# Starting the first attention loads and the first scores before stage 1 has drained: part stores and stack loads on the sync queue, PE waits ahead of stage 2, and the first maxes on the vector engine

A Trainium2 kernel in raw Bass, reviewed for correctness before it was run.

## The reference

~~~python
import numpy as np
import jax
import jax.numpy as jnp
def _softmax(x, axis=-1):
    return jax.nn.softmax(x, axis=axis)
def _gelu(x):
    return jax.nn.gelu(x, approximate=True)
def _silu(x):
    return jax.nn.silu(x)
def _sigmoid(x):
    return jax.nn.sigmoid(x)
def _layernorm(x, axis=-1, eps=1e-05):
    m = jnp.mean(x, axis=axis, keepdims=True)
    v = jnp.var(x, axis=axis, keepdims=True)
    return (x - m) / jnp.sqrt(v + eps)
def _scatter_add(tgt, idx, src, axis=0):
    return tgt.at[idx].add(src)
def _segment_sum(src, seg, n):
    return jax.ops.segment_sum(src, seg, n)
kernel_name = 'mk_flamingo_gated_d1_seqx_r8_dca19f'
def setup_inputs(seed: int=0):
    np.random.seed(seed)
    _w = jnp.asarray
    def _rec_inputs():
        import jax
        import jax.numpy as jnp
        _rk = jax.random.key(seed)
        x = -0.0002928 + 1 * jax.random.normal(jax.random.fold_in(_rk, 1), (32, 128, 128), jnp.float32)
        _lenS = 128 - jax.random.randint(jax.random.fold_in(_rk, 7), (32,), 0, max(1, 128 // 4) + 1, jnp.int32)
        _lenS2 = 128 - jax.random.randint(jax.random.fold_in(_rk, 8), (32,), 0, max(1, 128 // 4) + 1, jnp.int32)
        _ctx_1024P = jax.random.normal(jax.random.fold_in(_rk, 11), (32, 16, 128), jnp.float32)
        _ctx_1024c = jax.random.dirichlet(jax.random.fold_in(_rk, 511), 0.3 * jnp.ones((16,), jnp.float32), (32, 128))
        _ctx_1024t = jnp.einsum('bsk,bkd->bsd', _ctx_1024c, _ctx_1024P)
        _ctx_1024t = _ctx_1024t * jax.lax.rsqrt(jnp.mean(jnp.square(_ctx_1024t)) + 1e-12) * 0.953939
        ctx_1024 = -1.39393e-06 + 0.999914 * (_ctx_1024t + 0.3 * jax.random.normal(jax.random.fold_in(_rk, 611), (32, 128, 128), jnp.float32))
        _g = jax.random.normal(jax.random.fold_in(_rk, 9001), (2, 1), jnp.float32)
        _g = jnp.sign(_g) * jnp.maximum(jnp.abs(_g), 1.0) + (_g == 0) * 1.0
        g_xattn = _g[0]
        g_ffn = _g[1]
        return (x, ctx_1024, g_xattn, g_ffn)
    x, ctx_1024, g_xattn, g_ffn = _rec_inputs()
    def _L0_xattn_setup():
        import jax, jax.numpy as jnp
        import numpy as np
        import math
        N_HEAD = 16
        key = jax.random.key(seed)
        ks = jax.random.split(key, 11)
        B, T, D = (2, 256, 128)
        s = 0.02
        return {'q': jax.random.normal(ks[0], (B, T, D), jnp.float32), 'k': jax.random.normal(ks[1], (B, T, D), jnp.float32), 'v': jax.random.normal(ks[2], (B, T, D), jnp.float32), 'Wq': jax.random.normal(ks[3], (D, D), jnp.float32) * s, 'bq': jax.random.normal(ks[4], (D,), jnp.float32) * s, 'Wk': jax.random.normal(ks[5], (D, D), jnp.float32) * s, 'bk': jax.random.normal(ks[6], (D,), jnp.float32) * s, 'Wv': jax.random.normal(ks[7], (D, D), jnp.float32) * s, 'bv': jax.random.normal(ks[8], (D,), jnp.float32) * s, 'Wc': jax.random.normal(ks[9], (D, D), jnp.float32) * s, 'bc': jax.random.normal(ks[10], (D,), jnp.float32) * s}
    _L0_xattn_all = _L0_xattn_setup()
    _L0_xattn_in = {k: v for k, v in _L0_xattn_all.items() if k in ('Wq', 'bq', 'Wk', 'bk', 'Wv', 'bv', 'Wc', 'bc')}
    del _L0_xattn_all
    def _L0_ffn_setup():
        import jax, jax.numpy as jnp
        import numpy as np
        import math
        BETA = 0.9
        THRESHOLD = 1.0
        NUM_STEPS = 5
        ALPHA = 2.0
        @jax.custom_vjp
        def spike_fn(u):
            return (u > 0).astype(u.dtype)
        def _spike_fwd(u):
            return (spike_fn(u), u)
        def _spike_bwd(u, g):
            s = jnp.pi / 2.0 * ALPHA * u
            return (g * (ALPHA / 2.0) / (1.0 + s * s),)
        spike_fn.defvjp(_spike_fwd, _spike_bwd)
        key = jax.random.key(seed)
        k1, k2, k3 = jax.random.split(key, 3)
        n_embd = 128
        x = jax.random.normal(k1, (4, 256, n_embd), dtype=jnp.float32)
        W_fc = jax.random.normal(k2, (4 * n_embd, n_embd), dtype=jnp.float32) / math.sqrt(n_embd)
        W_proj = jax.random.normal(k3, (n_embd, 4 * n_embd), dtype=jnp.float32) / math.sqrt(4 * n_embd)
        return {'x': x, 'W_fc': W_fc, 'W_proj': W_proj}
    _L0_ffn_all = _L0_ffn_setup()
    _L0_ffn_in = {k: v for k, v in _L0_ffn_all.items() if k in ('W_fc', 'W_proj')}
    del _L0_ffn_all
    return {'x': x, 'ctx_1024': ctx_1024, 'g_xattn': g_xattn, 'g_ffn': g_ffn, 'L0_xattn_Wq': _L0_xattn_in['Wq'], 'L0_xattn_bq': _L0_xattn_in['bq'], 'L0_xattn_Wk': _L0_xattn_in['Wk'], 'L0_xattn_bk': _L0_xattn_in['bk'], 'L0_xattn_Wv': _L0_xattn_in['Wv'], 'L0_xattn_bv': _L0_xattn_in['bv'], 'L0_xattn_Wc': _L0_xattn_in['Wc'], 'L0_xattn_bc': _L0_xattn_in['bc'], 'L0_ffn_W_fc': _L0_ffn_in['W_fc'], 'L0_ffn_W_proj': _L0_ffn_in['W_proj']}
def reference(x, ctx_1024, g_xattn, g_ffn, L0_xattn_Wq, L0_xattn_bq, L0_xattn_Wk, L0_xattn_bk, L0_xattn_Wv, L0_xattn_bv, L0_xattn_Wc, L0_xattn_bc, L0_ffn_W_fc, L0_ffn_W_proj):
    import jax
    import jax.numpy as jnp
    def _L0_xattn_ref(q, k, v, Wq, bq, Wk, bk, Wv, bv, Wc, bc):
        import jax, jax.numpy as jnp
        import numpy as np
        import math
        N_HEAD = 16
        B, T, D = q.shape
        H = N_HEAD
        nd = D // H
        def proj(x, W, b):
            y = x @ W.T + b
            return y.reshape(B, T, H, nd).transpose(0, 2, 1, 3)
        qh = proj(q, Wq, bq)
        kh = proj(k, Wk, bk)
        vh = proj(v, Wv, bv)
        z = jnp.einsum('bhqd,bhkd->bhqk', qh, kh) / math.sqrt(nd)
        mask = jnp.tril(jnp.ones((T, T), dtype=bool))
        z = jnp.where(mask, z, -jnp.inf)
        attn = jax.nn.softmax(z, axis=-2)
        out = jnp.einsum('bhqk,bhkd->bhqd', attn, vh)
        out = out.transpose(0, 2, 1, 3).reshape(B, T, D)
        return out @ Wc.T + bc
    def _L0_ffn_ref(x, W_fc, W_proj):
        import jax, jax.numpy as jnp
        import numpy as np
        import math
        BETA = 0.9
        THRESHOLD = 1.0
        NUM_STEPS = 5
        ALPHA = 2.0
        @jax.custom_vjp
        def spike_fn(u):
            return (u > 0).astype(u.dtype)
        def _spike_fwd(u):
            return (spike_fn(u), u)
        def _spike_bwd(u, g):
            s = jnp.pi / 2.0 * ALPHA * u
            return (g * (ALPHA / 2.0) / (1.0 + s * s),)
        spike_fn.defvjp(_spike_fwd, _spike_bwd)
        h = jnp.square(jax.nn.relu(jnp.einsum('bsd,fd->bsf', x, W_fc)))
        y = jnp.einsum('bsf,df->bsd', h, W_proj)
        def step(mem, _):
            reset = jax.lax.stop_gradient(spike_fn(mem - THRESHOLD))
            mem_new = BETA * mem + y - reset * THRESHOLD
            spk = spike_fn(mem_new - THRESHOLD)
            return (mem_new, spk)
        mem0 = jnp.zeros_like(y)
        _, spks = jax.lax.scan(step, mem0, None, length=NUM_STEPS)
        return jnp.sum(spks, axis=0) / NUM_STEPS
    x = x + jnp.tanh(g_xattn[0]) * _L0_xattn_ref(_layernorm(x, axis=-1), ctx_1024, ctx_1024, L0_xattn_Wq, L0_xattn_bq, L0_xattn_Wk, L0_xattn_bk, L0_xattn_Wv, L0_xattn_bv, L0_xattn_Wc, L0_xattn_bc)
    x = x + jnp.tanh(g_ffn[0]) * _L0_ffn_ref(_layernorm(x, axis=-1), L0_ffn_W_fc, L0_ffn_W_proj)
    return x
_drawn_inputs = setup_inputs
def setup_inputs(seed=0):
    import zlib
    import numpy as np
    out = dict(_drawn_inputs(seed))
    spreads = {}
    factors = {'L0_xattn_Wq': 8.0,
     'L0_xattn_bq': 64.0,
     'L0_xattn_Wk': 8.0,
     'L0_xattn_bk': 26.482,
     'L0_xattn_bv': 4.925}
    for name, (base, spread) in spreads.items():
        noise = np.random.default_rng([zlib.crc32(name.encode()), seed]).standard_normal(out[name].shape)
        drawn = base * np.exp(spread * noise) if base else spread * noise
        out[name] = jnp.asarray(drawn.astype(out[name].dtype))
    for name, factor in factors.items():
        out[name] = (out[name] * factor).astype(out[name].dtype)
    return out
~~~

## The kernel before

This version passed the check below.

~~~python
from contextlib import ExitStack
import concourse.bass as bass
from concourse import mybir
ALU = mybir.AluOpType
ACT = mybir.ActivationFunctionType
AX_X = mybir.AxisListType.X
F32 = mybir.dt.float32
BF16 = mybir.dt.bfloat16
B = 32
T = 128
D = 128
H = 16
ND = D // H
FF = 4 * D
EPS = 1e-5
SCALE = float(ND) ** -0.5
MASKED = -1e30
BETA = 0.9
THRESHOLD = 1.0
STEPS = 5
PG = 4
NPG = B // PG
G = 2
NG = B // G
U = 4
J = H // U
PARTS = 3
TURN = PARTS * ND
ROWS = 96
STACK_INC = 16 * 2 * PARTS
SPIKE_OPS = 1 + 2 * (STEPS - 1)
VP = T + ND
assert PARTS * TURN <= ROWS
def gated_block_kernel(nc, x, ctxT, w_qkv, vectors, w_late, out):
    with ExitStack() as ctx:
        def sb(name, shape, dt=F32):
            return ctx.enter_context(nc.sbuf_tensor(name, shape, dt))
        def pb(name):
            return ctx.enter_context(nc.psum_tensor(name, [128, 512], F32))
        def sem(name):
            return ctx.enter_context(nc.semaphore(name))
        qkv_sb = sb("qkv_sb", [D, 3 * D + 2])
        wk, wq, wv = (qkv_sb[:, i * D:(i + 1) * D] for i in range(3))
        bk_col, bq_col = (qkv_sb[:, 3 * D + i:3 * D + i + 1] for i in range(2))
        late_sb = sb("late_sb", [128, D + FF + FF])
        wc, wfc = late_sb[:, 0:D], late_sb[:, D:D + FF]
        wproj = late_sb[:, D + FF:].rearrange("p (c d) -> p c d", d=D)
        vectors_sb = sb("vectors_sb", [128, 2 * D + 2])
        bv_row, bc_row, gates = vectors_sb[:, 0:D], vectors_sb[:, D:2 * D], vectors_sb[:, 2 * D:]
        bq_scaled = sb("bq_scaled", [D, 1])
        tanh_gates = sb("tanh_gates", [128, 2])
        spike_gain = sb("spike_gain", [128, 1])
        ident = sb("ident", [128, 128])
        ident_bf = sb("ident_bf", [128, 128], BF16)
        mask = sb("mask", [T, J * T], BF16)
        minus_half = sb("minus_half", [128, PG])
        eps = sb("eps", [128, PG])
        zero_col = sb("zero_col", [128, 1])
        idle = sb("idle", [128, 1])
        x_all = sb("x_all", [T, B, D])
        v_all = sb("v_all", [T, B, D])
        ctx_t = sb("ctx_t", [D, 2, PG * T])
        stats1 = sb("stats1", [T, PG, 6])
        moments1 = sb("moments1", [T, PG, 2])
        var_eps1 = sb("var_eps1", [T, PG])
        rstd1 = sb("rstd1", [T, PG])
        xn1 = sb("xn1", [T, PG, D])
        xn1_t = sb("xn1_t", [D, PG * T])
        q_parts = sb("q_parts", [D, PARTS, B * T], BF16)
        k_parts = sb("k_parts", [D, PARTS, B * T], BF16)
        q_full = sb("q_full", [D, 2, PG * T])
        k_full = sb("k_full", [D, 2, PG * T])
        q_rest = sb("q_rest", [D, PG * T])
        k_rest = sb("k_rest", [D, PG * T])
        q_stack = [sb(f"q_stack{i}", [ROWS, H, G * T], BF16) for i in range(2)]
        k_stack = [sb(f"k_stack{i}", [ROWS, H, G * T], BF16) for i in range(2)]
        probs = [sb(f"probs{i}", [T, H, T]) for i in range(2)]
        neg_max = sb("neg_max", [T, 2, H])
        row_sum = sb("row_sum", [T, 2, H])
        inv_sum = sb("inv_sum", [T, H])
        v_pad = [sb(f"v_pad{i}", [T, U * VP]) for i in range(2)]
        attn_t = sb("attn_t", [D, T])
        stats2 = sb("stats2", [T, 6])
        moments2 = sb("moments2", [T, 2])
        var_eps2 = sb("var_eps2", [T, 1])
        rstd2 = sb("rstd2", [T, 1])
        centred = sb("centred", [T, D])
        xn2 = sb("xn2", [T, 2, D])
        xn2_t = sb("xn2_t", [D, G * T])
        relu = sb("relu", [128, 2, 2 * G * T])
        hidden = sb("hidden", [128, 2, 2 * G * T])
        y_t = sb("y_t", [D, G * T])
        mem = [y_t] + [sb(f"mem{t}", [D, G * T]) for t in range(1, STEPS)]
        charge = sb("charge", [D, G * T])
        spikes = sb("spikes", [D, STEPS, G * T], BF16)
        q_dram = nc.dram_tensor("q_dram", [PARTS, D, B * T], BF16).ap()
        k_dram = nc.dram_tensor("k_dram", [2 * PARTS - 1, D, B * T], BF16).ap()
        bank = [pb(f"bank{i}") for i in range(8)]
        k_ps, q_ps, v_ps, t_ps = bank[0:2], bank[2:4], bank[4:6], bank[6:8]
        s_ps = bank[0:4]
        o_ps = bank[4][:, 0:T]
        y_ps = bank[4][:, 128:128 + D]
        tr_ps = bank[5]
        f_ps = bank[6:8]
        count_ps = tr_ps[:, G * T:G * T + G * D]
        qkv_loaded = sem("qkv_loaded")
        vectors_loaded = sem("vectors_loaded")
        late_loaded = sem("late_loaded")
        x_loaded = [sem(f"x_loaded{i}") for i in range(3)]
        ctx_loaded = [sem(f"ctx_loaded{i}") for i in range(2)]
        column_zeroed = sem("column_zeroed")
        k_stacks_zeroed = sem("k_stacks_zeroed")
        q_stack0_zeroed = sem("q_stack0_zeroed")
        q_stack1_zeroed = sem("q_stack1_zeroed")
        v_pad_zeroed = sem("v_pad_zeroed")
        tables_ready = sem("tables_ready")
        filled = sem("filled")
        gates_ready = sem("gates_ready")
        gates_scaled = sem("gates_scaled")
        bq_ready = sem("bq_ready")
        stats1_done = sem("stats1_done")
        moments1_ready = sem("moments1_ready")
        var_eps1_ready = sem("var_eps1_ready")
        rstd1_ready = sem("rstd1_ready")
        xn1_ready = sem("xn1_ready")
        xn1_turned = sem("xn1_turned")
        xn1_t_ready = sem("xn1_t_ready")
        k_projected = sem("k_projected")
        q_projected = sem("q_projected")
        v_projected = sem("v_projected")
        k_full_ready = sem("k_full_ready")
        q_full_ready = sem("q_full_ready")
        v_ready = sem("v_ready")
        q_rest_ready = sem("q_rest_ready")
        q_mid_ready = sem("q_mid_ready")
        q_split = sem("q_split")
        k_rest_ready = sem("k_rest_ready")
        k_split = sem("k_split")
        parts_stored = [sem(f"parts_stored{i}") for i in range(2)]
        stack_loaded = [sem(f"stack_loaded{i}") for i in range(2)]
        scores_ready = sem("scores_ready")
        max_ready = sem("max_ready")
        exp_done = sem("exp_done")
        inv_ready = sem("inv_ready")
        v_pad_ready = sem("v_pad_ready")
        pv_done = sem("pv_done")
        attn_t_ready = sem("attn_t_ready")
        y_ready = sem("y_ready")
        bias_added = sem("bias_added")
        x2_ready = sem("x2_ready")
        stats2_done = sem("stats2_done")
        moments2_ready = sem("moments2_ready")
        var_eps2_ready = sem("var_eps2_ready")
        rstd2_ready = sem("rstd2_ready")
        centred_ready = sem("centred_ready")
        xn2_ready = sem("xn2_ready")
        xn2_turned = sem("xn2_turned")
        xn2_t_ready = sem("xn2_t_ready")
        fc_done = sem("fc_done")
        relu_ready = sem("relu_ready")
        hidden_ready = sem("hidden_ready")
        proj_done = sem("proj_done")
        spike_op_done = sem("spike_op_done")
        spikes_ready = sem("spikes_ready")
        counted = sem("counted")
        result_ready = sem("result_ready")
        stored = sem("stored")
        x_tok = x.rearrange("b t d -> t b d")
        out_tok = out.rearrange("b t d -> t b d")
        STORE_INC = 16 * 3
        def stage1(eng, body):
            body(0, 0)
            body(1, 1)
            with eng.Fori(0, (NPG - 4) // 2) as t:
                body(t * 2 + 2, 2)
                body(t * 2 + 3, 3)
            body(NPG - 2, NPG - 2)
            body(NPG - 1, NPG - 1)
        def stage2(eng, body):
            first, tail, last = 8, B - 4, B + 7
            for s in range(first):
                body(s, s)
            with eng.Fori(0, (tail - first) // 4) as t:
                for i in range(4):
                    body(t * 4 + (first + i), first + i)
            for s in range(tail, last):
                body(s, s)
        def loads_of(g, p):
            return 16 * (g // 2 + 1) if isinstance(g, int) else (g - p) * 8 + 16
        def part(t, g, i):
            return t[:, i, bass.ds(g * (PG * T), PG * T)]
        def live(s0):
            odd = s0 % 2 == 1
            return dict(
                scores=s0 < B,
                next_scores=s0 + 1 < B,
                attend=1 <= s0 <= B,
                turn=2 <= s0 <= B + 1,
                fc=not odd and 4 <= s0 <= B + 2,
                proj=odd and 5 <= s0 <= B + 3,
                spikes_a=not odd and 6 <= s0 <= B + 4,
                spikes_b=odd and 7 <= s0 <= B + 5,
                finish=not odd and 8 <= s0 <= B + 6,
            )
        def group_of(s, s0, lag):
            if isinstance(s, int):
                return (s - lag) // 2
            return ((s - s0) // 2) + (s0 - lag) // 2
        def seq(b):
            return x_all[:, b, :] if isinstance(b, int) else x_all[:, bass.ds(b, 1), :].squeeze(1)
        def settle(dve):
            dve.memset(idle[:], 0.0)
        block = ctx.enter_context(nc.Block())
        @block.sync
        def _(sp):
            def load_ctx(g):
                sp.dma_start(ctx_t[:, g, :], ctxT[:, g * PG * T:(g + 1) * PG * T]).then_inc(ctx_loaded[g], 16)
            def load_x(first, n, loaded):
                b = slice(first * PG, (first + n) * PG)
                sp.dma_start(x_all[:, b, :], x_tok[:, b, :]).then_inc(loaded, 16)
            def keep_parts(g, g0):
                p = g0 % 2
                tok = bass.ds(g * (PG * T), PG * T)
                sp.wait_ge(q_split, g + 1)
                sp.wait_ge(k_split, g + 1)
                for first, n in ((0, PARTS), (PARTS, PARTS - 1)):
                    sp.dma_start(k_dram[first:first + n, :, tok].rearrange("s r t -> r s t"),
                                 k_parts[:, 0:n, tok]).then_inc(parts_stored[p], 16)
                sp.dma_start(q_dram[:, :, tok].rearrange("s r t -> r s t"), q_parts[:, :, tok]).then_inc(parts_stored[p], 16)
            def stack(g, g0):
                p = g0 % 2
                if g0 >= 2:
                    sp.wait_ge(scores_ready, g * (G * U) - G * U)
                for r in range(PARTS):
                    rows = slice(r * TURN, (r + 1) * TURN)
                    for dst, dram, first in ((k_stack, k_dram, r), (q_stack, q_dram, 0)):
                        src = dram[first:first + PARTS, :, bass.ds(g * (G * T), G * T)]\
                            .rearrange("s (d h) t -> (s d) h t", h=H)
                        sp.dma_start(dst[p][rows, :, :], src).then_inc(stack_loaded[p], 16)
            load_x(0, 1, x_loaded[0])
            load_ctx(0)
            load_x(1, 1, x_loaded[1])
            load_ctx(1)
            load_x(2, NPG - 2, x_loaded[2])
            sp.dma_start(late_sb[:], w_late).then_inc(late_loaded, 16)
            def body(g, g0):
                if g0 == NPG - 2:
                    sp.wait_ge(parts_stored[0], STORE_INC * (NPG // 2 - 1))
                    sp.wait_ge(k_stacks_zeroed, 1)
                    sp.wait_ge(q_stack0_zeroed, 1)
                    sp.wait_ge(q_stack1_zeroed, 1)
                    stack(0, 0)
                    stack(1, 1)
                keep_parts(g, g0)
            stage1(sp, body)
            for p in range(2):
                sp.wait_ge(parts_stored[p], STORE_INC * NPG // 2)
            LAG = 5
            def store(f):
                sp.dma_start(out_tok[:, bass.ds(f * G, G), :], x_all[:, bass.ds(f * G, G), :]).then_inc(stored, 16)
            for g in range(2, LAG + 1):
                stack(g, g)
            sp.wait_ge(result_ready, 1)
            store(0)
            with sp.Fori(0, (NG - LAG - 1) // 2) as t:
                for i in range(2):
                    stack(t * 2 + (LAG + 1 + i), LAG + 1 + i)
                    sp.wait_ge(result_ready, t * 2 + (i + 2))
                    store(t * 2 + (i + 1))
            for f in range(NG - LAG, NG):
                sp.wait_ge(result_ready, f + 1)
                store(f)
            sp.wait_ge(stored, 16 * NG)
        @block.scalar
        def _(act):
            act.dma_start(qkv_sb[:], w_qkv).then_inc(qkv_loaded, 16)
            act.dma_start(vectors_sb[:], vectors.partition_broadcast(128)).then_inc(vectors_loaded, 16)
            act.wait_ge(column_zeroed, 1)
            for t in k_stack:
                rows = t[64:ROWS, :, :].rearrange("r h t -> r (h t)").bitcast(F32)
                z = act.activation(rows, zero_col[64:ROWS, :].to_broadcast([ROWS - 64, H * G * T // 2]), ACT.Copy)
            z.then_inc(k_stacks_zeroed, 1)
            act.wait_ge(qkv_loaded, 16)
            act.wait_ge(vectors_loaded, 16)
            act.activation(tanh_gates[:], gates, ACT.Tanh).then_inc(gates_ready, 1)
            act.mul(bq_scaled[:], bq_col, SCALE).then_inc(bq_ready, 1)
            act.wait_ge(bq_ready, 1)
            def turn_evac(g):
                act.wait_ge(xn1_turned, g + 1)
                act.activation(xn1_t[:], t_ps[0][:], ACT.Copy).then_inc(xn1_t_ready, 1)
            def body(g, g0):
                p = g0 % 2
                act.wait_ge(k_projected, g + 1)
                if g0 >= 2:
                    act.wait_ge(k_split, g - 1)
                act.activation(k_full[:, p, :], k_ps[p][:], ACT.Identity, bias=bk_col)
                act.activation(part(k_parts, g, 0), k_ps[p][:], ACT.Identity, bias=bk_col).then_inc(k_full_ready, 1)
                if g0 == 0:
                    turn_evac(0)
                act.wait_ge(q_projected, g + 1)
                if g0 >= 2:
                    act.wait_ge(q_split, g - 1)
                act.activation(q_full[:, p, :], q_ps[p][:], ACT.Identity, bias=bq_scaled[:], scale=SCALE)
                act.activation(part(q_parts, g, 0), q_ps[p][:], ACT.Identity, bias=bq_scaled[:], scale=SCALE).then_inc(q_full_ready, 1)
                if g0 < NPG - 1:
                    turn_evac(g + 1)
                if g0 < NPG - 2:
                    act.wait_ge(v_projected, g + 1)
                    act.dma_start(ctx_t[:, p, :], ctxT[:, bass.ds(g * (PG * T) + 2 * PG * T, PG * T)])\
                        .then_inc(ctx_loaded[p], 16)
            stage1(act, body)
            def slot(s, s0):
                on = live(s0)
                p = s0 % 2
                def exps(u):
                    act.wait_ge(max_ready, s * U + (u + 1))
                    for j in range(J):
                        h = u * J + j
                        e = act.activation(probs[p][:, h, :], s_ps[u][:, j * T:(j + 1) * T], ACT.Exp,
                                           bias=neg_max[:, p, h:h + 1], accum_out=row_sum[:, p, h:h + 1])
                    e.then_inc(exp_done, 1)
                def relus(half):
                    f = group_of(s, s0, 4 + half)
                    act.wait_ge(fc_done, f * 2 + (half + 1))
                    if s0 >= 6:
                        act.wait_ge(hidden_ready, f * 2 + (half - 1))
                    act.activation(relu[:, half, :], f_ps[half][:], ACT.Relu).then_inc(relu_ready, 1)
                if on["scores"]:
                    if s0 >= 2:
                        act.wait_ge(pv_done, s - 1)
                        act.wait_ge(inv_ready, s - 1)
                    exps(0)
                if on["proj"]:
                    relus(1)
                if on["scores"]:
                    exps(1)
                if on["fc"]:
                    relus(0)
                if on["scores"]:
                    exps(2)
                    exps(3)
                if on["turn"] and p == 1:
                    act.wait_ge(xn2_turned, s - 1)
                    if s0 >= 5:
                        act.wait_ge(fc_done, group_of(s, s0, 3) * 2)
                    act.activation(xn2_t[:], tr_ps[:, 0:G * T], ACT.Copy).then_inc(xn2_t_ready, 1)
            stage2(act, slot)
        @block.gpsimd
        def _(pool):
            pool.memset(zero_col[:], 0.0).then_inc(column_zeroed, 1)
            pool.memset(ident[:], 0.0)
            pool.memset(ident_bf[:], 0.0)
            pool.memset(minus_half[:], -0.5)
            pool.memset(eps[:], EPS)
            pool.memset(mask[:], 0.0).then_inc(filled, 1)
            pool.wait_ge(filled, 1)
            for t in (ident, ident_bf):
                pool.affine_select(out=t[:], in_=t[:], compare_op=ALU.not_equal, fill=1.0, base=0,
                                   pattern=[[-1, 128]], channel_multiplier=1)
            mask_v = mask[:].rearrange("p (j q) -> p j q", j=J)
            pool.affine_select(out=mask_v, in_=mask_v, compare_op=ALU.is_ge, fill=MASKED, base=0,
                               pattern=[[0, J], [1, T]], channel_multiplier=-1).then_inc(tables_ready, 1)
            def rstd1_of(g, g0):
                if g0 >= 1:
                    pool.wait_ge(rstd1_ready, g)
                    pool.wait_ge(xn1_ready, g)
                pool.wait_ge(moments1_ready, g + 1)
                pool.tensor_tensor(var_eps1[:], moments1[:, :, 1], eps[:], ALU.add).then_inc(var_eps1_ready, 1)
                pool.wait_ge(var_eps1_ready, g + 1)
                pool.tensor_tensor(rstd1[:], var_eps1[:], minus_half[:], ALU.pow).then_inc(rstd1_ready, 1)
            pool.memset(q_stack[0][:].rearrange("r h t -> r (h t)").bitcast(F32), 0.0).then_inc(q_stack0_zeroed, 1)
            rstd1_of(0, 0)
            for t in v_pad:
                last = pool.memset(t[:], 0.0)
            last.then_inc(v_pad_zeroed, 1)
            rstd1_of(1, 1)
            def body(g, g0):
                p = g0 % 2
                pool.wait_ge(k_full_ready, g + 1)
                if g0 >= 1:
                    pool.wait_ge(k_split, g)
                pool.tensor_tensor(k_rest[:], k_full[:, p, :], part(k_parts, g, 0), ALU.subtract)
                pool.tensor_tensor(part(k_parts, g, 1), k_full[:, p, :], part(k_parts, g, 0), ALU.subtract).then_inc(k_rest_ready, 1)
                pool.wait_ge(k_rest_ready, g + 1)
                pool.tensor_tensor(part(k_parts, g, 2), k_rest[:], part(k_parts, g, 1), ALU.subtract).then_inc(k_split, 1)
                if g0 < NPG - 2:
                    rstd1_of(g + 2, g0 + 2)
            stage1(pool, body)
            def slot(s, s0):
                on = live(s0)
                p = s0 % 2
                if on["scores"]:
                    if s0 == 0:
                        pool.wait_ge(gates_scaled, 2)
                        pool.wait_ge(xn1_ready, NPG)
                    pool.tensor_tensor(seq(s), seq(s), bc_row, ALU.add).then_inc(bias_added, 1)
                if on["turn"]:
                    if s0 >= 3:
                        pool.wait_ge(xn2_ready, s - 2)
                    pool.wait_ge(moments2_ready, s - 1)
                    pool.tensor_tensor(var_eps2[:], moments2[:, 1:2], eps[:, 0:1], ALU.add).then_inc(var_eps2_ready, 1)
                    pool.wait_ge(var_eps2_ready, s - 1)
                    pool.tensor_tensor(rstd2[:], var_eps2[:], minus_half[:, 0:1], ALU.pow).then_inc(rstd2_ready, 1)
                    pool.tensor_tensor(centred[:], seq(s - 2), moments2[:, 0:1].to_broadcast([T, D]), ALU.subtract)\
                        .then_inc(centred_ready, 1)
                    pool.wait_ge(centred_ready, s - 1)
                    if s0 >= 4:
                        pool.wait_ge(xn2_turned, s - 3)
                    pool.wait_ge(rstd2_ready, s - 1)
                    pool.tensor_tensor(xn2[:, p, :], centred[:], rstd2[:].to_broadcast([T, D]), ALU.mult).then_inc(xn2_ready, 1)
                def square(half):
                    f = group_of(s, s0, 4 + half)
                    pool.wait_ge(relu_ready, f * 2 + (half + 1))
                    if s0 >= 6 and half == 0:
                        pool.wait_ge(proj_done, f)
                    pool.tensor_tensor(hidden[:, half, :], relu[:, half, :], relu[:, half, :], ALU.mult)\
                        .then_inc(hidden_ready, 1)
                if on["proj"]:
                    square(1)
                if on["fc"]:
                    square(0)
            stage2(pool, slot)
        @block.tensor
        def _(pe):
            pe.wait_ge(tables_ready, 1)
            pe.wait_ge(qkv_loaded, 16)
            def turn(g):
                pe.wait_ge(xn1_ready, g + 1)
                for i in range(PG):
                    t = pe.transpose(t_ps[0][:, i * T:(i + 1) * T], xn1[:, i, :], ident[:])
                t.then_inc(xn1_turned, 1)
            def body(g, g0):
                p = g0 % 2
                pe.wait_ge(ctx_loaded[p], loads_of(g, p))
                if g0 >= 2:
                    pe.wait_ge(k_full_ready, g - 1)
                pe.matmul(k_ps[p][:], wk, ctx_t[:, p, :], start=True, stop=True).then_inc(k_projected, 1)
                if g0 == 0:
                    turn(0)
                pe.wait_ge(xn1_t_ready, g + 1)
                if g0 >= 2:
                    pe.wait_ge(q_full_ready, g - 1)
                pe.matmul(q_ps[p][:], wq, xn1_t[:], start=True, stop=True).then_inc(q_projected, 1)
                if g0 >= 2:
                    pe.wait_ge(v_ready, g - 1)
                for i in range(PG):
                    m = pe.matmul(v_ps[p][:, i * D:(i + 1) * D], ctx_t[:, p, i * T:(i + 1) * T], wv, start=True, stop=True)
                m.then_inc(v_projected, 1)
                if g0 < NPG - 1:
                    turn(g + 1)
            stage1(pe, body)
            pe.wait_ge(k_stacks_zeroed, 1)
            pe.wait_ge(q_stack0_zeroed, 1)
            pe.wait_ge(q_stack1_zeroed, 1)
            pe.wait_ge(late_loaded, 16)
            pe.wait_ge(k_full_ready, NPG)
            pe.wait_ge(q_full_ready, NPG)
            pe.wait_ge(v_ready, NPG)
            def scores(u, b, b0):
                buf, i = (b0 // G) % 2, b0 % G
                tok = slice(i * T, (i + 1) * T)
                if u == 0 and i == 0:
                    pe.wait_ge(stack_loaded[buf], ((b - b0) // 4 + (b0 // 4 + 1)) * STACK_INC)
                if b0 >= 1:
                    pe.wait_ge(exp_done, b * U + (u + 1 - U))
                pe.matmul(s_ps[u][:], ident_bf[:], mask[:], start=True, stop=False)
                for j in range(J):
                    h = u * J + j
                    m = pe.matmul(s_ps[u][:, j * T:(j + 1) * T], k_stack[buf][:, h, tok], q_stack[buf][:, h, tok],
                                  start=False, stop=(j == J - 1))
                m.then_inc(scores_ready, 1)
            scores(0, 0, 0)
            scores(1, 0, 0)
            def slot(s, s0):
                on = live(s0)
                p = s0 % 2
                def attend(u):
                    if u == 0:
                        pe.wait_ge(v_pad_ready, s)
                        if s0 >= 2:
                            pe.wait_ge(x2_ready, s - 1)
                    for j in range(J):
                        m = pe.matmul(o_ps[32 * j:32 * j + 32, :], v_pad[1 - p][:, u * T + 32 * j:u * T + 32 * j + 32],
                                      probs[1 - p][:, u * J + j, :], start=(u == 0), stop=(u == U - 1))
                    if u == U - 1:
                        m.then_inc(pv_done, 1)
                def fc(c):
                    f = group_of(s, s0, 4)
                    if c == 0:
                        pe.wait_ge(xn2_t_ready, f + 1)
                        if s0 >= 6:
                            pe.wait_ge(spike_op_done, f * SPIKE_OPS + (1 - SPIKE_OPS))
                    if c == 2 and s0 >= 6:
                        pe.wait_ge(relu_ready, f * 2)
                    m = pe.matmul(f_ps[c // 2][:, (c % 2) * G * T:(c % 2 + 1) * G * T], wfc[:, c * 128:(c + 1) * 128],
                                  xn2_t[:], start=True, stop=True)
                    if c % 2 == 1:
                        m.then_inc(fc_done, 1)
                def proj(c):
                    f = group_of(s, s0, 5)
                    if c % 2 == 0:
                        pe.wait_ge(hidden_ready, f * 2 + (c // 2 + 1))
                    m = pe.matmul(f_ps[0][:, 0:G * T], wproj[:, c, :], hidden[:, c // 2, (c % 2) * G * T:(c % 2 + 1) * G * T],
                                  start=(c == 0), stop=(c == FF // 128 - 1))
                    if c == FF // 128 - 1:
                        m.then_inc(proj_done, 1)
                if on["scores"]:
                    scores(2, s, s0)
                if on["finish"]:
                    f = group_of(s, s0, 8)
                    pe.wait_ge(spikes_ready, f * STEPS + STEPS)
                    if s0 <= B + 2:
                        pe.wait_ge(xn2_t_ready, group_of(s, s0, 4) + 1)
                    for i in range(G):
                        for t in range(STEPS):
                            m = pe.matmul(count_ps[:, i * D:(i + 1) * D], spikes[:, t, i * T:(i + 1) * T], ident_bf[:],
                                          start=(t == 0), stop=(t == STEPS - 1))
                    m.then_inc(counted, 1)
                if on["fc"]:
                    fc(0)
                    fc(1)
                if on["proj"]:
                    proj(0)
                    proj(1)
                if on["scores"]:
                    scores(3, s, s0)
                if on["attend"]:
                    attend(0)
                    attend(1)
                if on["next_scores"]:
                    scores(0, s + 1, s0 + 1)
                if on["attend"]:
                    attend(2)
                    attend(3)
                if on["next_scores"]:
                    scores(1, s + 1, s0 + 1)
                if on["turn"]:
                    pe.wait_ge(xn2_ready, s - 1)
                    if p == 0 and s0 >= 4:
                        pe.wait_ge(xn2_t_ready, group_of(s, s0, 2))
                    if p == 0 and s0 >= 8:
                        pe.wait_ge(result_ready, group_of(s, s0, 8) + 1)
                    pe.transpose(tr_ps[:, p * T:(p + 1) * T], xn2[:, p, :], ident[:]).then_inc(xn2_turned, 1)
                if on["attend"]:
                    pe.wait_ge(attn_t_ready, s)
                    pe.matmul(y_ps, attn_t[:], wc, start=True, stop=True).then_inc(y_ready, 1)
                if on["fc"]:
                    fc(2)
                    fc(3)
                if on["proj"]:
                    proj(2)
                    proj(3)
            stage2(pe, slot)
        @block.vector
        def _(dve):
            def moments_of(g, g0):
                if g0 >= 1:
                    dve.wait_ge(moments1_ready, g)
                dve.wait_ge(x_loaded[min(g0, 2)], 16)
                settle(dve)
                for i in range(PG):
                    st = dve.bn_stats(stats1[:, i, :], x_all[:, bass.ds(g * PG + i, 1), :].squeeze(1)
                                      if not isinstance(g, int) else x_all[:, g * PG + i, :])
                st.then_inc(stats1_done, 1)
                if g0 >= 1:
                    dve.wait_ge(rstd1_ready, g)
                dve.wait_ge(stats1_done, g + 1)
                settle(dve)
                for i in range(PG):
                    ag = dve.bn_aggr(moments1[:, i, :], stats1[:, i, :])
                ag.then_inc(moments1_ready, 1)
            def normalise(g, g0):
                dve.wait_ge(moments1_ready, g + 1)
                dve.wait_ge(rstd1_ready, g + 1)
                if g0 >= 1:
                    dve.wait_ge(xn1_turned, g)
                for i in range(PG):
                    xs = x_all[:, g * PG + i, :] if isinstance(g, int) else x_all[:, bass.ds(g * PG + i, 1), :].squeeze(1)
                    n = dve.tensor_scalar(xn1[:, i, :], xs, moments1[:, i, 0:1], rstd1[:, i:i + 1], ALU.subtract, ALU.mult)
                n.then_inc(xn1_ready, 1)
            dve.memset(q_stack[1][64:ROWS, :, :].rearrange("r h t -> r (h t)").bitcast(F32), 0.0).then_inc(q_stack1_zeroed, 1)
            moments_of(0, 0)
            normalise(0, 0)
            moments_of(1, 1)
            dve.wait_ge(vectors_loaded, 16)
            dve.wait_ge(gates_ready, 1)
            dve.tensor_scalar(spike_gain[:], tanh_gates[:, 1:2], 1.0 / STEPS, None, ALU.mult).then_inc(gates_scaled, 1)
            dve.tensor_scalar(bc_row, bc_row, tanh_gates[:, 0:1], None, ALU.mult).then_inc(gates_scaled, 1)
            bv_b = bv_row.unsqueeze(1).to_broadcast([T, PG, D])
            def body(g, g0):
                p = g0 % 2
                if g0 < NPG - 1:
                    normalise(g + 1, g0 + 1)
                if g0 < NPG - 2:
                    moments_of(g + 2, g0 + 2)
                dve.wait_ge(v_projected, g + 1)
                dve.tensor_tensor(v_all[:, bass.ds(g * PG, PG), :], v_ps[p][:].rearrange("p (b d) -> p b d", b=PG), bv_b,
                                  ALU.add).then_inc(v_ready, 1)
                if g0 >= 1:
                    dve.wait_ge(q_split, g)
                dve.wait_ge(q_full_ready, g + 1)
                dve.tensor_tensor(q_rest[:], q_full[:, p, :], part(q_parts, g, 0), ALU.subtract).then_inc(q_rest_ready, 1)
                dve.wait_ge(q_rest_ready, g + 1)
                dve.tensor_copy(part(q_parts, g, 1), q_rest[:]).then_inc(q_mid_ready, 1)
                dve.wait_ge(q_mid_ready, g + 1)
                dve.tensor_tensor(part(q_parts, g, 2), q_rest[:], part(q_parts, g, 1), ALU.subtract).then_inc(q_split, 1)
            stage1(dve, body)
            dve.wait_ge(v_ready, NPG)
            dve.wait_ge(v_pad_zeroed, 1)
            dve.wait_ge(gates_scaled, 2)
            def maxes(u, b, b0):
                dve.wait_ge(scores_ready, b * U + (u + 1))
                if u == 0 and b0 >= 2:
                    dve.wait_ge(exp_done, b * U - U)
                dve.tensor_reduce(neg_max[:, b0 % 2, u * J:(u + 1) * J], s_ps[u][:].rearrange("p (j q) -> p j q", j=J),
                                  AX_X, ALU.max, negate=True).then_inc(max_ready, 1)
            maxes(0, 0, 0)
            maxes(1, 0, 0)
            def slot(s, s0):
                on = live(s0)
                p = s0 % 2
                def spike_ops(ops):
                    if not (on["spikes_a"] or on["spikes_b"]):
                        return
                    f = group_of(s, s0, 6 if on["spikes_a"] else 7)
                    for n in ops:
                        if n == 0:
                            dve.wait_ge(proj_done, f + 1)
                            if s0 >= 8:
                                dve.wait_ge(spike_op_done, f * SPIKE_OPS)
                            op = dve.tensor_copy(y_t[:], f_ps[0][:, 0:G * T])
                        else:
                            before, after = mem[(n - 1) // 2], mem[(n + 1) // 2]
                            dve.wait_ge(spike_op_done, f * SPIKE_OPS + n)
                            if n % 2:
                                op = dve.scalar_tensor_tensor(out=charge[:], in0=before[:], scalar=BETA, in1=y_t[:],
                                                              op0=ALU.mult, op1=ALU.add)
                            else:
                                op = dve.scalar_tensor_tensor(out=mem[n // 2][:], in0=before[:], scalar=THRESHOLD,
                                                              in1=charge[:], op0=ALU.is_gt, op1=ALU.subtract, reverse1=True)
                        op.then_inc(spike_op_done, 1)
                        if n % 2 or n == SPIKE_OPS - 1:
                            t = n // 2
                            if t == 0 and s0 >= 8:
                                dve.wait_ge(counted, f)
                            if n == SPIKE_OPS - 1:
                                dve.wait_ge(spike_op_done, f * SPIKE_OPS + SPIKE_OPS)
                            dve.tensor_scalar(spikes[:, t, :], mem[t][:], THRESHOLD, None, ALU.is_gt)\
                                .then_inc(spikes_ready, 1)
                first_op = 1 if on["spikes_a"] else 5
                if on["spikes_a"]:
                    spike_ops([0])
                if on["scores"]:
                    maxes(2, s, s0)
                if on["attend"]:
                    dve.wait_ge(exp_done, s * U)
                    if s0 >= 2:
                        dve.wait_ge(v_pad_ready, s - 1)
                    dve.reciprocal(inv_sum[:], row_sum[:, 1 - p, :]).then_inc(inv_ready, 1)
                if on["attend"]:
                    dve.wait_ge(inv_ready, s)
                    if s0 >= 3:
                        dve.wait_ge(pv_done, s - 2)
                    dst = v_pad[1 - p][:].rearrange("p (u r) -> p u r", u=U)[:, :, 0:T]\
                        .rearrange("p u (j c) -> p u j c", j=J)[:, :, :, 0:ND]
                    vb = v_all[:, s - 1, :] if isinstance(s, int) else v_all[:, bass.ds(s - 1, 1), :].squeeze(1)
                    dve.tensor_tensor(dst, vb.rearrange("p (u j d) -> p u j d", u=U, j=J),
                                      inv_sum[:].rearrange("p (u j) -> p u j", u=U).unsqueeze(3).to_broadcast([T, U, J, ND]),
                                      ALU.mult).then_inc(v_pad_ready, 1)
                if on["finish"]:
                    f = group_of(s, s0, 8)
                    dve.wait_ge(counted, f + 1)
                    xs = x_all[:, bass.ds(f * G, G), :]
                    dve.scalar_tensor_tensor(out=xs, in0=count_ps.rearrange("p (b d) -> p b d", b=G), scalar=spike_gain[:],
                                             in1=xs, op0=ALU.mult, op1=ALU.add).then_inc(result_ready, 1)
                spike_ops([first_op])
                if on["scores"]:
                    maxes(3, s, s0)
                spike_ops([first_op + 1])
                if on["next_scores"]:
                    maxes(0, s + 1, s0 + 1)
                if on["attend"]:
                    dve.wait_ge(pv_done, s)
                    if s0 >= 2:
                        dve.wait_ge(y_ready, s - 1)
                    dve.tensor_copy(attn_t[:], o_ps).then_inc(attn_t_ready, 1)
                spike_ops([first_op + 2])
                if on["next_scores"]:
                    maxes(1, s + 1, s0 + 1)
                if on["attend"]:
                    dve.wait_ge(y_ready, s)
                    dve.wait_ge(bias_added, s)
                    xs = seq(s - 1)
                    dve.scalar_tensor_tensor(out=xs, in0=y_ps, scalar=tanh_gates[:, 0:1], in1=xs,
                                             op0=ALU.mult, op1=ALU.add).then_inc(x2_ready, 1)
                spike_ops([first_op + 3])
                if on["attend"]:
                    if s0 >= 2:
                        dve.wait_ge(moments2_ready, s - 1)
                    dve.wait_ge(x2_ready, s)
                    settle(dve)
                    dve.bn_stats(stats2[:], xs).then_inc(stats2_done, 1)
                if on["attend"]:
                    if s0 >= 2:
                        dve.wait_ge(centred_ready, s - 1)
                        dve.wait_ge(rstd2_ready, s - 1)
                    dve.wait_ge(stats2_done, s)
                    settle(dve)
                    dve.bn_aggr(moments2[:], stats2[:]).then_inc(moments2_ready, 1)
            stage2(dve, slot)
_OUT = ((B, T, D), "float32")
def kernel(x, ctx_1024, g_xattn, g_ffn, L0_xattn_Wq, L0_xattn_bq, L0_xattn_Wk, L0_xattn_bk, L0_xattn_Wv,
           L0_xattn_bv, L0_xattn_Wc, L0_xattn_bc, L0_ffn_W_fc, L0_ffn_W_proj):
    import numpy as np
    import concourse.bacc as bacc
    from concourse.bass_utils import run_bass_kernel_spmd
    def t(a):
        return np.ascontiguousarray(np.asarray(a).T)
    def by_dim(a):
        return np.ascontiguousarray(np.asarray(a).reshape(H, ND, -1).transpose(1, 0, 2).reshape(D, -1))
    wc_rows = t(L0_xattn_Wc).reshape(U, J, ND, D).transpose(1, 0, 2, 3).reshape(D, D)
    w_proj = t(L0_ffn_W_proj).reshape(FF // 128, 128, D).transpose(1, 0, 2).reshape(128, FF)
    laid_out = dict(
        x=np.ascontiguousarray(x),
        ctxT=np.ascontiguousarray(np.asarray(ctx_1024).reshape(B * T, D).T),
        w_qkv=np.concatenate([t(by_dim(L0_xattn_Wk)), t(by_dim(L0_xattn_Wq)), t(L0_xattn_Wv),
                              by_dim(L0_xattn_bk), by_dim(L0_xattn_bq)], axis=1),
        vectors=np.concatenate([np.asarray(a) for a in (L0_xattn_bv, L0_xattn_bc, g_xattn, g_ffn)]),
        w_late=np.concatenate([wc_rows, t(L0_ffn_W_fc), w_proj], axis=1),
    )
    nc = bacc.Bacc("TRN2", target_bir_lowering=False, num_devices=1)
    arrays, args = {}, []
    for name, a in laid_out.items():
        arrays[f"in_{name}"] = a
        args.append(nc.dram_tensor(f"in_{name}", a.shape, mybir.dt.from_np(a.dtype), kind="ExternalInput").ap())
    args.append(nc.dram_tensor("out_0", _OUT[0], mybir.dt.from_np(np.dtype(_OUT[1])), kind="ExternalOutput").ap())
    gated_block_kernel(nc, *args)
    r = run_bass_kernel_spmd(nc, [arrays], core_ids=[0])
    return r.results[0]["out_0"]
~~~

## The change

The change shortens the passage from the projection stage to the attention stage. Stacks 0 and 1 need only tokens of group 0, so the sync engine now loads them around the store of group 5 instead of before group 6. The tensor engine computes the first two score banks as soon as the K banks are free, and leaves the waits for Q, V and the late weights until afterwards. The vector engine takes those two maxima inside the last stage-1 body, so the first exponentials can begin while the last Q split is still running.

~~~diff
--- before.py
+++ after.py
@@ -242,18 +242,21 @@
             load_x(1, 1, x_loaded[1])
             load_ctx(1)
             load_x(2, NPG - 2, x_loaded[2])
             sp.dma_start(late_sb[:], w_late).then_inc(late_loaded, 16)
-            def body(g, g0):
-                if g0 == NPG - 2:
-                    sp.wait_ge(parts_stored[0], STORE_INC * (NPG // 2 - 1))
-                    sp.wait_ge(k_stacks_zeroed, 1)
-                    sp.wait_ge(q_stack0_zeroed, 1)
-                    sp.wait_ge(q_stack1_zeroed, 1)
-                    stack(0, 0)
-                    stack(1, 1)
-                keep_parts(g, g0)
-            stage1(sp, body)
+            keep_parts(0, 0)
+            with sp.Fori(0, (NPG - 4) // 2) as t:
+                for i in range(2):
+                    keep_parts(t * 2 + (1 + i), 1 + i)
+            sp.wait_ge(parts_stored[0], STORE_INC)
+            sp.wait_ge(k_stacks_zeroed, 1)
+            sp.wait_ge(q_stack0_zeroed, 1)
+            stack(0, 0)
+            keep_parts(NPG - 3, NPG - 3)
+            sp.wait_ge(q_stack1_zeroed, 1)
+            stack(1, 1)
+            for g in range(NPG - 2, NPG):
+                keep_parts(g, g)
             for p in range(2):
                 sp.wait_ge(parts_stored[p], STORE_INC * NPG // 2)
             LAG = 5
             def store(f):
@@ -448,15 +451,8 @@
                 m.then_inc(v_projected, 1)
                 if g0 < NPG - 1:
                     turn(g + 1)
             stage1(pe, body)
-            pe.wait_ge(k_stacks_zeroed, 1)
-            pe.wait_ge(q_stack0_zeroed, 1)
-            pe.wait_ge(q_stack1_zeroed, 1)
-            pe.wait_ge(late_loaded, 16)
-            pe.wait_ge(k_full_ready, NPG)
-            pe.wait_ge(q_full_ready, NPG)
-            pe.wait_ge(v_ready, NPG)
             def scores(u, b, b0):
                 buf, i = (b0 // G) % 2, b0 % G
                 tok = slice(i * T, (i + 1) * T)
                 if u == 0 and i == 0:
@@ -468,10 +464,17 @@
                     h = u * J + j
                     m = pe.matmul(s_ps[u][:, j * T:(j + 1) * T], k_stack[buf][:, h, tok], q_stack[buf][:, h, tok],
                                   start=False, stop=(j == J - 1))
                 m.then_inc(scores_ready, 1)
+            pe.wait_ge(k_stacks_zeroed, 1)
+            pe.wait_ge(q_stack0_zeroed, 1)
+            pe.wait_ge(q_stack1_zeroed, 1)
+            pe.wait_ge(k_full_ready, NPG)
             scores(0, 0, 0)
             scores(1, 0, 0)
+            pe.wait_ge(q_full_ready, NPG)
+            pe.wait_ge(v_ready, NPG)
+            pe.wait_ge(late_loaded, 16)
             def slot(s, s0):
                 on = live(s0)
                 p = s0 % 2
                 def attend(u):
@@ -585,8 +588,14 @@
             dve.wait_ge(vectors_loaded, 16)
             dve.wait_ge(gates_ready, 1)
             dve.tensor_scalar(spike_gain[:], tanh_gates[:, 1:2], 1.0 / STEPS, None, ALU.mult).then_inc(gates_scaled, 1)
             dve.tensor_scalar(bc_row, bc_row, tanh_gates[:, 0:1], None, ALU.mult).then_inc(gates_scaled, 1)
+            def maxes(u, b, b0):
+                dve.wait_ge(scores_ready, b * U + (u + 1))
+                if u == 0 and b0 >= 2:
+                    dve.wait_ge(exp_done, b * U - U)
+                dve.tensor_reduce(neg_max[:, b0 % 2, u * J:(u + 1) * J], s_ps[u][:].rearrange("p (j q) -> p j q", j=J),
+                                  AX_X, ALU.max, negate=True).then_inc(max_ready, 1)
             bv_b = bv_row.unsqueeze(1).to_broadcast([T, PG, D])
             def body(g, g0):
                 p = g0 % 2
                 if g0 < NPG - 1:
@@ -595,8 +604,11 @@
                     moments_of(g + 2, g0 + 2)
                 dve.wait_ge(v_projected, g + 1)
                 dve.tensor_tensor(v_all[:, bass.ds(g * PG, PG), :], v_ps[p][:].rearrange("p (b d) -> p b d", b=PG), bv_b,
                                   ALU.add).then_inc(v_ready, 1)
+                if g0 == NPG - 1:
+                    maxes(0, 0, 0)
+                    maxes(1, 0, 0)
                 if g0 >= 1:
                     dve.wait_ge(q_split, g)
                 dve.wait_ge(q_full_ready, g + 1)
                 dve.tensor_tensor(q_rest[:], q_full[:, p, :], part(q_parts, g, 0), ALU.subtract).then_inc(q_rest_ready, 1)
@@ -607,16 +619,8 @@
             stage1(dve, body)
             dve.wait_ge(v_ready, NPG)
             dve.wait_ge(v_pad_zeroed, 1)
             dve.wait_ge(gates_scaled, 2)
-            def maxes(u, b, b0):
-                dve.wait_ge(scores_ready, b * U + (u + 1))
-                if u == 0 and b0 >= 2:
-                    dve.wait_ge(exp_done, b * U - U)
-                dve.tensor_reduce(neg_max[:, b0 % 2, u * J:(u + 1) * J], s_ps[u][:].rearrange("p (j q) -> p j q", j=J),
-                                  AX_X, ALU.max, negate=True).then_inc(max_ready, 1)
-            maxes(0, 0, 0)
-            maxes(1, 0, 0)
             def slot(s, s0):
                 on = live(s0)
                 p = s0 % 2
                 def spike_ops(ops):
~~~

## The check

The check is the build for the chip, then a run in the instruction-level simulator with its race detector on. The run must end, and the outputs must be finite and agree with the reference within bounds. The ways it can end:

A. it passes
B. a data race: two accesses to the same memory (SBUF, PSUM or DRAM) that nothing orders, a PSUM bank conflict among them
C. a semaphore race: a wait that different increments can meet, or an increment or clear that is not ordered with a wait and can change what the wait sees
D. deadlock or hang: instructions wait on each other for ever, whether the build finds the cycle, the simulator stops, or the run times out
E. NaN or inf turns up in an output or on the way
F. wrong values: finite, but they differ from the reference by more than the check allows
G. a read of memory that was never written or still holds another tile's data, or an access out of bounds
H. the build refuses the kernel: no space, an operand or instruction that the hardware rules do not allow, or a check of the builder such as low-precision accumulation
I. the chip stops the program with an error

## The review, before the run

**PSUM banks.** `scores(0, 0, 0)` and `scores(1, 0, 0)` write banks 0 and 1, which were `k_ps[0]` and `k_ps[1]`. Their last readers are the ACT evacuations of groups 6 and 7. `pe.wait_ge(k_full_ready, NPG)` still precedes both scores. Banks 2 and 3 are first written by `scores(2, ...)` and `scores(3, ...)` in slot 0, after `pe.wait_ge(q_full_ready, NPG)`. Bank 4 is first used in slot 1, after `v_ready` reaches 8. These are safe.

**Stack buffers.** `stack(0, 0)` follows `k_stacks_zeroed` and `q_stack0_zeroed`. `stack(1, 1)` follows `q_stack1_zeroed`. PE keeps its own waits on all three, and waits for `stack_loaded[0]` at 96, which is six DMAs of 16. Stack 2 waits for `scores_ready` at 8, so only one load per buffer is in flight. Safe.

**Deadlock.** In body 7, DVE blocks in `maxes(0, 0, 0)` until PE has scored.
- PE needs `k_full_ready` at 8, the zeroing and stack 0. ACT's last body needs splits up to group 5 only.
- SP issues stack 0 after `keep_parts(4)`, which needs `q_split` at 5. None of this needs DVE's split of group 7.
- `v_ready` is raised before the maxes, so PE's later wait for 8 is met. No cycle.

**Maxes.** `scores_ready` goes 1, 2 and `max_ready` goes 1, 2 in the old order. `neg_max` has no earlier reader. The move is taken only at `g0 == NPG - 1`, outside the loop. Safe.

**Loop indices on SP.** The Fori makes two trips and stores groups 1, 2 and then 3, 4. With group 0 before it and 5, 6, 7 after it, all eight are stored once. The parities from `1 + i` are right. Each `parts_stored` semaphore ends at 4 × 48 = 192, which matches the last wait.

**parts_stored[0], the least trusted place.** The new wait is `sp.wait_ge(parts_stored[0], STORE_INC)`, with STORE_INC = 48. When SP reaches it, groups 0, 2 and 4 have all been issued on this semaphore: nine DMAs of 16, 144 in all. `keep_parts` waits only on `q_split` and `k_split`, never on an earlier store, so nothing orders group 2's or group 4's completion after group 0's.

Any three of the nine can therefore bring the value to 48, for example two stores of group 0 and one of group 2. Increments from different engines' shares can also mix. `stack(0, 0)` and `stack(1, 1)` read tokens 0 to 511 of `q_dram` and `k_dram`, which belong to group 0 alone, so the wait does not prove what the reads need.

The old code waited for `STORE_INC * (NPG // 2 - 1)` = 144 with exactly groups 0, 2 and 4 issued. That was the full total and had only one way to be met.

One sync queue does not rescue the new count. The Trainium skill's "DMA: Bandwidth & Descriptors" says that completion is not FIFO per issuing engine, and that DMAs in flight on a shared semaphore can fill each other's count.

Every other DMA wait in the kernel is a full total or has a single load in flight: `x_loaded` has three semaphores, `ctx_loaded` is gated by `v_projected`, and `stored` is awaited only at 16 × NG. This is the only partial count.

In simulated time group 0 will have landed long before, so the numbers would probably be right. The detector should object to the wait itself. If it instead goes by memory, it would report the DRAM write of `keep_parts(0)` against the read in `stack(0, 0)`. If it takes same-queue DMAs as ordered, the kernel passes. A sound form would wait for 144 here, or give group 0 its own semaphore.

**Numerics, shapes and dtypes.** Unchanged.

Chances: A 0.19, B 0.10, C 0.66, D 0.02, E 0.003, F 0.01, G 0.01, H 0.005, I 0.002.

Forecast: C.

## The result

The version failed with a semaphore race.

~~~text
SemaphoreRace: SP (I-114) waits for semaphore $136 parts_stored0 >= 48, which can be met by SP (I-60) (incremented it to 16), SP (I-61) (incremented it to 32), SP (I-62) (incremented it to 48) and also by SP (I-101) (incremented it to 112), SP (I-106) (incremented it to 128), SP (I-109) (incremented it to 144): on hardware the wait may pass after either.
~~~

## The repair

A later version passed the same check. Against the failing version:

~~~diff
--- before.py
+++ after.py
@@ -219,14 +219,14 @@
                 b = slice(first * PG, (first + n) * PG)
                 sp.dma_start(x_all[:, b, :], x_tok[:, b, :]).then_inc(loaded, 16)
             def keep_parts(g, g0):
-                p = g0 % 2
+                kept = parts_stored[min(g0, 1)]
                 tok = bass.ds(g * (PG * T), PG * T)
                 sp.wait_ge(q_split, g + 1)
                 sp.wait_ge(k_split, g + 1)
                 for first, n in ((0, PARTS), (PARTS, PARTS - 1)):
                     sp.dma_start(k_dram[first:first + n, :, tok].rearrange("s r t -> r s t"),
-                                 k_parts[:, 0:n, tok]).then_inc(parts_stored[p], 16)
-                sp.dma_start(q_dram[:, :, tok].rearrange("s r t -> r s t"), q_parts[:, :, tok]).then_inc(parts_stored[p], 16)
+                                 k_parts[:, 0:n, tok]).then_inc(kept, 16)
+                sp.dma_start(q_dram[:, :, tok].rearrange("s r t -> r s t"), q_parts[:, :, tok]).then_inc(kept, 16)
             def stack(g, g0):
                 p = g0 % 2
                 if g0 >= 2:
@@ -256,8 +256,7 @@
             stack(1, 1)
             for g in range(NPG - 2, NPG):
                 keep_parts(g, g)
-            for p in range(2):
-                sp.wait_ge(parts_stored[p], STORE_INC * NPG // 2)
+            sp.wait_ge(parts_stored[1], STORE_INC * (NPG - 1))
             LAG = 5
             def store(f):
                 sp.dma_start(out_tok[:, bass.ds(f * G, G), :], x_all[:, bass.ds(f * G, G), :]).then_inc(stored, 16)
~~~

## Which parts matter

Each of these was run through the same check:

- only the part of the repair at lines 259 to 260 (from `for p in range(2):`) of the failing version: failed with a semaphore race, as before
- the repair without its part at lines 259 to 260 (from `for p in range(2):`) of the failing version: deadlocked ("DeadlockException: Deadlock detected! / simulate(): machine quiescent with 9 timeline(s) still parked — deadlock: /   core 0 I-1071: parked on SemWait { wait: SyncWait { sync_type: semaphore, id: 151, ant_name: Some("moments2_ready"), wait_mode: sem_ge_imm, wait_value: Some(3), wait_reg: None }, receive_overhead_ns: 35 }")

## Why

The fault is the wait `sp.wait_ge(parts_stored[0], STORE_INC)` that the change put before `stack(0, 0)`. STORE_INC is 48, the increments of one group's three stores. But `keep_parts` chooses its semaphore by `p = g0 % 2`, so all even groups count on `parts_stored[0]`.

In program order SP runs `keep_parts(0, 0)`, then two trips of the Fori, which store groups 1, 2 and then 3, 4. When it reaches the wait, groups 0, 2 and 4 have all been issued on this semaphore: nine DMAs of 16, or 144. `keep_parts` waits only for `q_split` and `k_split`, never for an earlier store. So nothing orders group 0's completions before those of groups 2 and 4, and a count of 48 does not say whose stores have landed.

The message says this with numbers. I-60, I-61 and I-62 bring the semaphore to 16, 32 and 48, which are group 0's three stores. I-101, I-106 and I-109 bring it to 112, 128 and 144. Group 2 takes the count from 48 to 96, so those values belong to group 4, stored by the `i = 1` half of the loop in its second trip. The wait may be met by either set. Why the tool names group 4's increments and not group 2's is not shown.

What the wait should prove is that group 0's parts are in DRAM. `stack(0, 0)` and `stack(1, 1)` read tokens 0 to 511 of `q_dram` and `k_dram`, which group 0 alone writes. The earlier version waited for `STORE_INC * (NPG // 2 - 1)`, which is 144, with exactly 144 issued, so every increment had to be in.

The cure is `kept = parts_stored[min(g0, 1)]` with the two `.then_inc(kept, 16)` uses, which cover a group's three stores. Group 0 now has `parts_stored[0]` to itself, and 48 is its full total. Groups 1 to 7 share `parts_stored[1]`, on which nothing waits until all are issued. This removes the ambiguity itself and does not merely hide it from the check.

The last part, `sp.wait_ge(parts_stored[1], STORE_INC * (NPG - 1))`, has nothing to do with the race but must follow from the new assignment. Alone it failed with the semaphore race as before. Without it the repair deadlocked. In that run SP comes first to `for p in range(2)`, whose first wait wants 192 on `parts_stored[0]`, where only 48 ever arrive. The calls of `stack` for groups 2 to 5 stand after that wait in SP's code, so they never issue.

The rest follows by counting.
- PE in slot 3 calls `scores(0, s + 1, s0 + 1)` for sequence 4, which wants `stack_loaded[0]` at 192 and has 96.
- DVE, in its slot 3, stops at the matching `maxes`, before that slot's `moments2_ready` increment, so that semaphore stays at 2.
- Pool in slot 4 waits for `moments2_ready` at 3, which agrees with the line printed. The printed waiter is thus far downstream of the holder; the other eight parked timelines are not shown.

Waiting for 144 at the new place, with the old assignment, would also be a full total; not run. Whether a memory race would have been reported after the semaphore race is not settled either.

## On a chip

It could do harm: the skill page on DMA says that stores in flight on one semaphore can fill each other's count and that completion is not FIFO per issuing engine, and it reports stale data seen on trn2 from such sharing. Here `stack(0, 0)` or `stack(1, 1)` could load bytes of `q_dram` or `k_dram` that group 0's stores had not yet written, giving wrong scores for sequences 0 to 3. By the code group 4's stores are issued only after `q_split` reaches 5, so group 0 would usually have landed long before; no run on a chip is shown.

## The review in hindsight

The review was right in letter and in cause. The deciding step was to count what has been issued when the wait is reached: "groups 0, 2 and 4 have all been issued on this semaphore: nine DMAs of 16, 144 in all", set against a wait of 48. It then checked that no earlier store is awaited in `keep_parts`, and it compared the new count with the old one, a full total of 144.

It also separated the question of order in time, where group 0 would probably land first, from what the wait proves. That kept it from passing the version because the values would come out right.

Of its two remedies, giving group 0 its own semaphore is the one the repair took. It did not say that the closing wait of `STORE_INC * NPG // 2` on each semaphore must then change as well; the partial run shows that leaving it deadlocks.

## What to carry to other kernels

When a wait on a DMA semaphore is moved or its value lowered, count every increment that can have been issued before the wait is met, from any engine and with loop trips included. If the wait asks for less than that total and nothing else orders those increments, different DMAs can meet it, and issuing them from one queue does not order their completions. Give the transfers that must have landed a semaphore of their own, and recount every other wait on the semaphores whose increments moved, or a total that can no longer be reached will stop the kernel.
